# A change to a kernel

A Trainium2 kernel in raw Bass. Each change is traced through the code before it is run; then its result is given, and at the end why.

## The inputs

The reference program's inputs, by name, type and shape:

~~~text
x: float32 [16, 64, 64, 64]
L0_conv_w_theta: float32 [8, 64]
L0_conv_w_phi: float32 [8, 64]
L0_conv_w_g: float32 [32, 64]
L0_conv_w_o: float32 [64, 32]
L0_conv_gamma: float32 []
L1_conv_w_pam1: float32 [64, 64, 3, 3]
L1_conv_bn_pam1_g: float32 [64]
L1_conv_bn_pam1_b: float32 [64]
L1_conv_bn_pam1_m: float32 [64]
L1_conv_bn_pam1_v: float32 [64]
L1_conv_w_cam1: float32 [64, 64, 3, 3]
L1_conv_bn_cam1_g: float32 [64]
L1_conv_bn_cam1_b: float32 [64]
L1_conv_bn_cam1_m: float32 [64]
L1_conv_bn_cam1_v: float32 [64]
L1_conv_w_pam2: float32 [64, 64, 3, 3]
L1_conv_bn_pam2_g: float32 [64]
L1_conv_bn_pam2_b: float32 [64]
L1_conv_bn_pam2_m: float32 [64]
L1_conv_bn_pam2_v: float32 [64]
L1_conv_w_cam2: float32 [64, 64, 3, 3]
L1_conv_bn_cam2_g: float32 [64]
L1_conv_bn_cam2_b: float32 [64]
L1_conv_bn_cam2_m: float32 [64]
L1_conv_bn_cam2_v: float32 [64]
L1_conv_wq: float32 [8, 64]
L1_conv_bq: float32 [8]
L1_conv_wk: float32 [8, 64]
L1_conv_bk: float32 [8]
L1_conv_wv: float32 [64, 64]
L1_conv_bv: float32 [64]
L1_conv_gamma_pa: float32 [1]
L1_conv_gamma_ca: float32 [1]
L1_conv_w_out: float32 [64, 64]
L1_conv_b_out: float32 [64]
~~~

## The kernel

This version passes the check below. Parts that the changes do not touch are left out, as marked.

~~~python
from contextlib import ExitStack
import concourse.bass as bass
from concourse import mybir
ALU = mybir.AluOpType
ACT = mybir.ActivationFunctionType
AX = mybir.AxisListType
F32 = mybir.dt.float32
F32R = mybir.dt.float32r
B, C, H, W = 16, 64, 64, 64
L = H * W
P = 128
CHUNK = 512
NCH = L // CHUNK
ROWS = CHUNK // W
QT = CHUNK // P
HP, WP = H + 2, W + 2
TAPS = 9
C8, C2 = C // 8, C // 2
KEYS = (L // 4, L)
TILES = (KEYS[0] // P, KEYS[1] // P)
TILE_OFF = (0, TILES[0] * NCH)
GROUP = 4
GROUPS = TILES[1] // GROUP
PAIRS = (TILES[0] // 2, TILES[1] // 2)
PAIRS_ALL = (PAIRS[0] + PAIRS[1]) * NCH
TILES_ALL = (TILES[0] + TILES[1]) * NCH
STEPS = 2 * NCH
RING0 = ((0, None), (1, None), (0, 0), (1, 1), (0, 2), (2, None), (1, 3), (0, 4))
UNITS = (4, 5, 4, 5, 5, 4, 4, 1)
FIRST_UNIT = tuple(sum(UNITS[:g]) for g in range(GROUPS + 1))
POST_GROUP = 5
POST_UNIT = FIRST_UNIT[POST_GROUP] + 1
CAM_GROUP = 6
CAM_UNIT = FIRST_UNIT[CAM_GROUP] + 1
NUM_UNIT, LAST_OCT_UNIT, SUM_UNIT, NORM_UNITS, OCT_UNITS = 3, 6, 11, (12, 14, 15, 17), (21, 26)
def plan_ring():
    order, had, plan = [0, 1], {0: None, 1: None, 2: None}, {}
    for u in range(sum(UNITS)):
        if u == FIRST_UNIT[3]:
            order.insert(0, 2)
        for user in ["post"] * (u == POST_UNIT) + ["cam"] * (u == CAM_UNIT) + [u]:
            bank = order.pop(0)
            order.append(bank)
            plan[user] = (bank, had[bank])
            had[bank] = user
    return plan
RING = plan_ring()
(BN1_G, BN1_B, BN1_M, BN1_V, BN2_G, BN2_B, BN2_M, BN2_V, B_QK, B_V, B_OUT, GAMMA0, GAMMA_PA, GAMMA_CA,
 MASK_HALF, MASK_QK) = range(16)
NCOL = 16
def build(nc, x, cols, ident, w_in0, w_o0, w_qk, w_v, w_c1, w_c2p, w_c2c, w_out, out):
    ctx = ExitStack()
    with ctx:
        def sb(name, shape, dt=F32):
            return ctx.enter_context(nc.sbuf_tensor(name, shape, dt))
        def sem(name):
            return ctx.enter_context(nc.semaphore(name))
        work = ctx.enter_context(nc.psum_tensor("work", [P, 4, CHUNK], F32))
        ring = ctx.enter_context(nc.psum_tensor("ring", [P, 2, CHUNK], F32))
        acc = ctx.enter_context(nc.psum_tensor("acc", [P, 2, CHUNK], F32))
        col = sb("col", [P, NCOL])
        idn = sb("idn", [P, P])
        neg_idn = sb("neg_idn", [P, P])
        two_idn = sb("two_idn", [P, P])
        wi0 = sb("wi0", [P, P])
        proj_y = sb("proj_y", [P, P])
        proj_p = sb("proj_p", [P, P])
        wqk = sb("wqk", [P, C])
        w1 = sb("w1", [P, 2, TAPS, P], F32R)
        w2p = sb("w2p", [P, TAPS, P], F32R)
        w2c = sb("w2c", [P, TAPS, P], F32R)
        wout = sb("wout", [P, C])
        bn = sb("bn", [P, 2, 6])
        bqk_m = sb("bqk_m", [C, 1])
        bv_g = sb("bv_g", [P, 2])
        x_in = sb("x_in", [P, L])
        y_pad = sb("y_pad", [P, HP, WP], F32R)
        c_pad = sb("c_pad", [P, HP, WP], F32R)
        pc = sb("pc", [P, L])
        pt_ct = sb("pt_ct", [P, TILES[1], 2 * C])
        gt = sb("gt", [P, TILES[0], 2 * C2])
        ones = sb("ones", [P, C])
        keys = sb("keys", [P, L], F32R)
        qall = sb("qall", [C, L])
        qs = sb("qs", [P, 2, CHUNK], F32R)
        pooled = sb("pooled", [P, KEYS[0]])
        probs = sb("probs", [P, 2 * GROUP, CHUNK])
        duos = sb("duos", [P, 2, CHUNK])
        quads = sb("quads", [P, 4, CHUNK])
        octs = sb("octs", [P, 4, CHUNK])
        upper_lower = sb("upper_lower", [P, 2, CHUNK])
        half_num = upper_lower[0:C, 0, :]
        inv_t = upper_lower[0:C, 1, :]
        ostage = upper_lower[C:P, :, :]
        half_sum = sb("half_sum", [C, CHUNK])
        sums = sb("sums", [C, CHUNK])
        wnum = sb("wnum", [P, CHUNK])
        inv_c = sb("inv_c", [P, CHUNK // 32])
        inv = sb("inv", [P, CHUNK])
        mx = sb("mx", [P, 2, QT, 8])
        mx1 = sb("mx1", [P, 2, QT])
        mx_cols = sb("mx_cols", [P, 2, QT, 32])
        coarse = sb("coarse", [P, 2, CHUNK])
        part = sb("part", [P, 2, CHUNK])
        bsum = probs[:, 0:2, :]
        feat = probs[:, 2:4, :]
        en = sb("en", [C, C])
        ex = sb("ex", [C, C])
        attn = sb("attn", [C, 2, C])
        cam_w = sb("cam_w", [P, P])
        st = sb("st", [C, 6])
        wtmp = pc
        consts_in = sem("consts_in")
        consts_ready = sem("consts_ready")
        setup_act = sem("setup_act")
        setup_dve = sem("setup_dve")
        x_loaded = sem("x_loaded")
        in0_ready = sem("in0_ready")
        theta_coarse = sem("theta_coarse")
        in0_used = sem("in0_used")
        phi_coarse = sem("phi_coarse")
        pool_done = sem("pool_done")
        phi_split = sem("phi_split")
        gt_ready = sem("gt_ready")
        gt_copied = sem("gt_copied")
        staged = sem("staged")
        smax_ready = sem("smax_ready")
        max_done = sem("max_done")
        mx_step = sem("mx_step")
        mx_ready = sem("mx_ready")
        row_ready = sem("row_ready")
        row_in = sem("row_in")
        scores_ready = sem("scores_ready")
        exp_done = sem("exp_done")
        probs_used = sem("probs_used")
        duo_ready = sem("duo_ready")
        quad_ready = sem("quad_ready")
        oct_ready = sem("oct_ready")
        ones_done = sem("ones_done")
        num_half = sem("num_half")
        sum_half = sem("sum_half")
        num_taken = sem("num_taken")
        sum_taken = sem("sum_taken")
        norm_step = sem("norm_step")
        u_ready = sem("u_ready")
        post_ready = sem("post_ready")
        post_coarse = sem("post_coarse")
        post_split = sem("post_split")
        conv1_ready = sem("conv1_ready")
        pc_ready = sem("pc_ready")
        tr_ready = sem("tr_ready")
        tr_copied = sem("tr_copied")
        energy_ready = sem("energy_ready")
        cam_step = sem("cam_step")
        cam_exp = sem("cam_exp")
        attn_ready = sem("attn_ready")
        attn_t_ready = sem("attn_t_ready")
        cam_w_ready = sem("cam_w_ready")
        qk_ready = sem("qk_ready")
        qk_coarse = sem("qk_coarse")
        qk_split = sem("qk_split")
        cam_ready = sem("cam_ready")
        cam_coarse = sem("cam_coarse")
        cam_split = sem("cam_split")
        conv2_ready = sem("conv2_ready")
        part_ready = sem("part_ready")
        branch_sum = sem("branch_sum")
        feat_ready = sem("feat_ready")
        out_ready = sem("out_ready")
        out_staged = sem("out_staged")
        out_stored = [sem(f"out_stored{i}") for i in range(2)]
        def tile_no(b, layer, c, u):
            return b * TILES_ALL + c * TILES[layer] + (layer * NCH * TILES[0] + u)
        def pair_no(b, layer, c, q):
            return b * PAIRS_ALL + c * PAIRS[layer] + (layer * NCH * PAIRS[0] + q)
        def step_no(b, layer, c):
            return b * STEPS + (c + NCH * layer)
        def chunk(c):
            return bass.ds(c * CHUNK, CHUNK)
        def image_rows(tile, c):
            return tile[:, bass.ds(c * ROWS + 1, ROWS), 1:1 + W]
        def chunk_loop(eng, step, before, after):
            for c in range(before):
                step(c, c % 2)
            with eng.Fori(0, (NCH - before - after) // 2) as turn:
                for k in range(2):
                    step(turn * 2 + (before + k), (before + k) % 2)
            for c in range(NCH - after, NCH):
                step(c, c % 2)
        def post_out(layer, c, odd):
            if layer == 0:
                return acc[:, 1 - odd, :]
            return ring[:, 1, :] if is_last(c) else ring_bank("post")
        def ring_bank(user):
            bank = RING[user][0]
            return ring[:, bank, :] if bank < 2 else acc[:, 1, :]
        def ring_bank0(u, par):
            bank = RING0[u][0]
            return ring[:, bank, :] if bank < 2 else acc[:, 1 - par, :]
        def early(c, n):
            return isinstance(c, int) and c < n
        def is_last(c):
            return isinstance(c, int) and c == NCH - 1
        def settle(eng):
            eng.wait_ge(consts_ready, 1)
        block = ctx.enter_context(nc.Block())
        @block.sync
        def _(sp):
            loads = [(col[:], cols), (idn[:], ident), (two_idn[0:C, 0:C], ident[0:C, 0:C]),
                     (two_idn[0:C, C:P], ident[0:C, 0:C]), (two_idn[C:P, 0:C], ident[0:C, 0:C]),
                     (two_idn[C:P, C:P], ident[0:C, 0:C]), (wi0[0:C, :], w_in0), (proj_y[C:96, :], w_o0),
                     (proj_p[C:P, :], w_v), (wqk[0:C, :], w_qk), (wtmp[:, 0:TAPS * P], w_c1),
                     (wtmp[:, TAPS * P:TAPS * (P + C)], w_c2p), (wtmp[:, TAPS * (P + C):TAPS * 2 * P], w_c2c),
                     (wout[:], w_out), (proj_y[0:C, 0:C], ident[0:C, 0:C]), (proj_y[0:C, C:P], ident[0:C, 0:C]),
                     (proj_p[0:C, 0:C], ident[0:C, 0:C]), (proj_p[0:C, C:P], ident[0:C, 0:C])]
            assert len(loads) == N_LOADS
            for dst, src in loads:
                sp.dma_start(dst, src).then_inc(consts_in, 16)
            for s in out_stored:
                sp.sem_inc(s, 16)
            sp.dma_start(x_in[0:C, :], x[0]).then_inc(x_loaded, 16)
            def store(b, c, par):
                sp.wait_ge(out_staged, b * NCH + (c + 1 + 2))
                sp.dma_start(out_view(b, c), ostage[:, par, :]).then_inc(out_stored[par], 16)
            def out_view(b, c):
                return out[bass.ds(b, 1), :, chunk(c)].rearrange("o c l -> (o c) l")
            def stores(b):
                chunk_loop(sp, lambda c, par: store(b, c, par), 0, 0)
            with sp.Fori(0, B - 1) as b:
                sp.wait_ge(post_ready, b * STEPS + NCH)
                sp.dma_start(x_in[0:C, :], x[bass.ds(b + 1, 1)].rearrange("o c l -> (o c) l")).then_inc(x_loaded, 16)
                stores(b)
            sp.wait_ge(post_ready, (B - 1) * STEPS + NCH)
            sp.dma_start(x_in[0:C, :], x[B - 1]).then_inc(x_loaded, 16)
            stores(B - 1)
            for s in out_stored:
                sp.wait_ge(s, 16 + B * NCH // 2 * 16)
        @block.gpsimd
        def _(pool):
            pool.sem_inc(quad_ready, 2)
            def quad(b, c, g):
                at = b * (NCH * GROUPS) + (c * GROUPS + g)
                slot = GROUP * (g % 2)
                pool.wait_ge(exp_done, pair_no(b, 1, c, 2 * g + 2 + 2))
                pool.wait_ge(quad_ready, at + 2)
                nc.gpsimd.tensor_tensor(duos[:, :, :], probs[:, slot:slot + 2, :], probs[:, slot + 2:slot + 4, :],
                                        ALU.add).then_inc(duo_ready, 1)
                if g % 2 == 0:
                    pool.wait_ge(oct_ready, b * (NCH * GROUPS // 2) + (c * (GROUPS // 2) + g // 2 + 1))
                pool.wait_ge(duo_ready, at + 1)
                nc.gpsimd.tensor_tensor(quads[:, g % 4, :], duos[:, 0, :], duos[:, 1, :],
                                        ALU.add).then_inc(quad_ready, 1)
            def divide(b, c):
                pool.wait_ge(norm_step, step_no(b, 0, c) * 3 + 3)
                nc.gpsimd.tensor_tensor(x_in[C:96, chunk(c)], sums[C2:C, :], inv[C2:C, :], ALU.mult)\
                    .then_inc(u_ready, 1)
            with pool.Fori(0, B) as b:
                with pool.Fori(0, NCH) as c:
                    divide(b, c)
                with pool.Fori(0, NCH) as c:
                    for g in range(GROUPS):
                        quad(b, c, g)
        @block.tensor
        def _(pe):
            def mm(o, a, r, start=True, stop=True):
                return nc.tensor.matmul(o, a, r, start=start, stop=stop)
            pe.sem_inc(probs_used, 4)
            pe.sem_inc(ones_done, 2)
            pe.sem_inc(out_ready, 2)
            pe.wait_ge(consts_ready, 1)
            def max_unit(b, layer, c, par, u, bank, before=None):
                n = TILES[layer] // QT
                lt, kc = u if isinstance(u, tuple) else (u // n, u % n)
                if before is not None:
                    pe.wait_ge(max_done, tile_no(b, layer, c, before + 1 + 2))
                mm(ring[:, bank, :] if isinstance(bank, int) else bank, qs[:, par, lt * P:(lt + 1) * P],
                   keys[:, kc * CHUNK:(kc + 1) * CHUNK]).then_inc(smax_ready, 1)
            def max_row(b, layer, c, par, bank):
                pe.wait_ge(mx_ready, step_no(b, layer, c) + 1)
                for lt in range(QT):
                    last = mm(ring[0:32, bank, lt * P:(lt + 1) * P], mx_cols[:, par, lt, :], neg_idn[:, :])
                last.then_inc(row_ready, 1)
            def project(b, layer, c, odd):
                pe.wait_ge(u_ready, step_no(b, layer, c) + 1 + 1)
                w, r = (proj_y, x_in) if layer == 0 else (proj_p, pc)
                mm(post_out(layer, c, odd), w[:, :], r[:, chunk(c)]).then_inc(post_ready, 1)
            def score_pair(b, layer, c, par, q):
                pe.wait_ge(exp_done, pair_no(b, layer, c, q + 1))
                for t in (2 * q, 2 * q + 1):
                    last = mm(work[:, t % 4, :], keys[:, t * P:(t + 1) * P], qs[:, par, :])
                last.then_inc(scores_ready, 1)
            def weigh_pair(b, layer, c, par, q):
                pe.wait_ge(exp_done, pair_no(b, layer, c, q + 1 + 2))
                if q == 0 and layer == 0:
                    pe.wait_ge(sum_taken, step_no(b, 0, c) + 1)
                    if not early(c, 2):
                        pe.wait_ge(post_split, step_no(b, 0, c) - 2 + 1)
                if q == 0 and layer == 1:
                    pe.wait_ge(num_taken, b * NCH + (c + 1))
                for t in (2 * q, 2 * q + 1):
                    h = C * (t % 2)
                    w, bank = (gt[:, t, :], par) if layer == 0 else (pt_ct[:, t, 0:C], 0)
                    last = mm(acc[h:h + C, bank, :], w, probs[:, t % 8, :], start=(q == 0),
                              stop=(q == PAIRS[layer] - 1))
                last.then_inc(probs_used, 1)
            def sum_pair(b, c, k):
                pe.wait_ge(oct_ready, b * (NCH * GROUPS // 2) + (c * (GROUPS // 2) + 2 * k + 2 + 2))
                if k == 0:
                    pe.wait_ge(sum_taken, step_no(b, 1, c) + 2)
                for h in range(2):
                    last = mm(acc[C * h:C * h + C, 1, :], ones[:, :], octs[:, 2 * k + h, :], start=(k == 0),
                              stop=(k == 1))
                last.then_inc(ones_done, 1)
            def attend0(b, c, par):
                nxt = not is_last(c)
                def unit(u):
                    if nxt:
                        if u == 5 and not early(c, 1):
                            pe.wait_ge(sum_taken, step_no(b, 0, c) + 2)
                        max_unit(b, 0, c + 1, 1 - par, u, ring_bank0(u, par), RING0[u][1])
                if nxt:
                    pe.wait_ge(staged, step_no(b, 0, c) + 2)
                unit(0)
                pe.wait_ge(row_in, step_no(b, 0, c) + 1)
                score_pair(b, 0, c, par, 0)
                unit(1)
                score_pair(b, 0, c, par, 1)
                unit(2)
                weigh_pair(b, 0, c, par, 0)
                unit(3)
                score_pair(b, 0, c, par, 2)
                unit(4)
# ... lines 333 to 347 left out
            def attend1(b, c, par):
# ... lines 349 to 351 left out
                def ring_free(user):
                    had = RING[user][1]
                    if had == "post" and not before:
                        had = RING["post"][1]
                    if had == "post":
                        pe.wait_ge(post_split, step_no(b, 1, c) + 1)
                    elif had == "cam":
                        pe.wait_ge(cam_split, b * NCH + (c + 1))
                    elif had is not None and nxt:
                        pe.wait_ge(max_done, tile_no(b, 1, c + 1, had + 1 + 2))
                for g in range(GROUPS):
# ... lines 363 to 367 left out
                    def unit():
                        if units:
                            u = units.pop(0)
                            ring_free(u)
                            max_unit(b, 1, c + 1, 1 - par, u, ring_bank(u))
# ... lines 373 to 381 left out
                    if cam:
                        ring_free("cam")
                        mm(ring_bank("cam"), cam_w[:, :], pc[:, chunk(c)]).then_inc(cam_ready, 1)
                    if post or cam:
                        unit()
# ... lines 387 to 409 left out
            def proj0(b, c, par):
                if early(c, 1):
                    pe.wait_ge(x_loaded, b * 16 + 16)
                    pe.wait_ge(num_taken, b * NCH + 1)
                elif early(c, 2):
                    pe.wait_ge(sum_taken, step_no(b, 0, 0) + 2)
                else:
                    pe.wait_ge(in0_used, b * NCH + (c - 1))
                mm(acc[:, par, :], wi0[:, :], x_in[:, chunk(c)]).then_inc(in0_ready, 1)
            def conv1(b, c, between=()):
                if c == 0:
# ... lines 421 to 426 left out
                for i in range(2 * TAPS):
                    half, tap = divmod(i, TAPS)
                    dy, dx = divmod(tap, 3)
                    last = mm(work[:, c % 2, :], w1[:, half, tap, :],
                              y_pad[:, ROWS * c + dy:ROWS * c + dy + ROWS, dx:dx + W],
                              start=(i == 0), stop=(i == 2 * TAPS - 1))
                    if i == 2 * TAPS - 1:
# ... lines 434 to 436 left out
            def transposes(b, c):
                if c == 0:
                    pe.wait_ge(post_split, step_no(b, 0, NCH - 1) + 1)
                if c >= 1:
                    pe.wait_ge(tr_copied, b * NCH + c)
                for i in range(QT):
                    t = QT * c + i
                    last = nc.tensor.transpose(acc[:, 1, i * P:(i + 1) * P], pc[:, t * P:(t + 1) * P], idn[:, :])
                last.then_inc(tr_ready, 1)
            def energy(b, c):
                if c == 0:
                    pe.wait_ge(post_split, step_no(b, 0, NCH) + 1)
                pe.wait_ge(tr_copied, b * NCH + c + 1)
                for i in range(QT):
                    t = QT * c + i
                    ct = pt_ct[:, t, C:2 * C]
                    last = mm(acc[0:C, 0, 0:C], ct, ct, start=(t == 0), stop=(t == TILES[1] - 1))
                if c == NCH - 1:
                    last.then_inc(energy_ready, 1)
            def query_key(b, c):
                pe.wait_ge(pc_ready, b * NCH + c + 1)
                if c >= 2:
                    pe.wait_ge(qk_split, b * NCH + (c - 1))
                mm(work[0:C, 2 + c % 2, :], wqk[:, :], pc[:, chunk(c)]).then_inc(qk_ready, 1)
            def conv2(b, c, par):
                if early(c, 1):
                    pe.wait_ge(cam_split, b * NCH + NCH)
                    pe.wait_ge(post_split, step_no(b, 1, NCH - 1) + 1)
                pe.wait_ge(branch_sum, b * NCH + (c + 1))
                for k, (pad, w) in enumerate(((y_pad, w2p), (c_pad, w2c))):
                    for tap in range(TAPS):
                        dy, dx = divmod(tap, 3)
# ... lines 469 to 483 left out
            def out_project(b, c, par):
                pe.wait_ge(feat_ready, b * NCH + (c + 1 + 2))
                pe.wait_ge(out_staged, b * NCH + (c + 1))
                mm(ring[0:C, par, :], wout[:, :], feat[:, par, :]).then_inc(out_ready, 1)
# ... lines 488 to 494 left out
                if output:
                    pe.wait_ge(max_done, tile_no(b, 0, 0, QT + 2))
                    output()
                for t in range(TILES[0]):
                    last = nc.tensor.transpose(acc[:, 0, t * 32:(t + 1) * 32], pooled[96:P, t * P:(t + 1) * P],
                                               idn[96:P, 96:P])
                last.then_inc(gt_ready, 1)
                for u in range(QT, TILES[0]):
                    if u == QT + 1 and output:
                        pe.wait_ge(out_staged, b * NCH + 2)
                    max_unit(b, 0, 0, 0, (u % QT, u // QT), u % 2, u - 2)
                max_row(b, 0, 0, 0, 1)
                pe.wait_ge(gt_copied, b + 1)
            chunk_loop(pe, lambda c, par: proj0(0, c, par), 2, 0)
            start0(0)
            with pe.Fori(0, B) as b:
                chunk_loop(pe, lambda c, par: attend0(b, c, par), 2, 2)
                conv1(b, 0)
                pe.wait_ge(sum_taken, step_no(b, 0, NCH) + 2)
                project(b, 0, NCH - 2, 0)
                def first_unit(kc, lt):
                    u = kc * QT + lt
                    if u == 0:
                        pe.wait_ge(staged, step_no(b, 1, 0) + 1)
                    if lt == 0:
                        pe.wait_ge(qk_split, b * NCH + (kc + 1))
                    max_unit(b, 1, 0, 0, (lt, kc), u % 2, u - 2 if u >= 2 else None)
                for c in range(1, NCH + 2):
                    units = [lambda kc=c - 2, lt=lt: first_unit(kc, lt) for lt in range(QT)] if c >= 2 else []
                    if c < NCH:
                        conv1(b, c, units[:3])
                        for unit in units[3:]:
                            unit()
                        units = []
                    if c == NCH:
                        query_key(b, c - 1)
                        units.pop(0)()
                        units.pop(0)()
                    if c >= 2:
                        energy(b, c - 2)
                    if c < NCH:
                        query_key(b, c - 1)
                    if c <= NCH:
                        transposes(b, c - 1)
                    for unit in units:
                        unit()
                    if c == 1:
                        project(b, 0, NCH - 1, 1)
                max_row(b, 1, 0, 0, 1)
                chunk_loop(pe, lambda c, par: attend1(b, c, par), 1, 1)
                weigh_pair(b, 1, NCH - 1, 1, 2 * GROUPS - 1)
                chunk_loop(pe, lambda c, par: conv2(b, c, par), 2, 0)
                start0(b + 1, lambda: out_project(b, NCH - 1, 1))
        @block.scalar
        def _(act):
            def affine(o, i, scale=1.0, bias=0.0):
                return nc.scalar.activation(o, i, ACT.Identity, bias=bias, scale=scale)
            act.sem_inc(exp_done, 2)
            act.sem_inc(feat_ready, 2)
            act.wait_ge(setup_dve, 1)
            for k in range(2):
                nc.scalar.activation(bn[:, k, 1:2], bn[:, k, 0:1], ACT.Sqrt).then_inc(setup_act, 1)
            act.wait_ge(consts_ready, 1)
            def stage(b, layer, c, par):
                nc.scalar.copy(qs[0:C, par, :], qall[:, chunk(c)]).then_inc(staged, 1)
            def copy_num(b, c):
                act.wait_ge(probs_used, pair_no(b, 1, c + 1, 4))
                act.wait_ge(num_taken, b * NCH + (c + 1))
                nc.scalar.copy(half_num[:, :], acc[C:P, 0, :]).then_inc(num_half, 1)
            def copy_sum(b, layer, c, par):
                if layer == 0:
                    act.wait_ge(probs_used, pair_no(b, 0, c + 1, 4))
                else:
                    act.wait_ge(ones_done, b * (NCH * 2) + (c * 2 + 2 + 2))
                act.wait_ge(sum_taken, step_no(b, layer, c) + 2)
                nc.scalar.copy(half_sum[:, :], acc[C:P, par if layer == 0 else 1, :]).then_inc(sum_half, 1)
            def split_post(b, layer, c, odd):
                act.wait_ge(post_ready, step_no(b, layer, c) + 1)
                act.wait_ge(post_split, step_no(b, layer, c) + 1)
                affine(coarse[:, 0, :].bitcast(F32R), post_out(layer, c, odd), scale=col[:, MASK_HALF:MASK_HALF + 1],
                       bias=bv_g[:, 1:2] if layer else 0.0).then_inc(post_coarse, 1)
            def row(b, layer, c, par, bank):
                act.wait_ge(row_ready, step_no(b, layer, c) + 1)
                nc.scalar.copy(qs[32:C, par, :], ring[0:32, bank, :]).then_inc(row_in, 1)
            def exponentials(b, layer, c, q):
                act.wait_ge(scores_ready, pair_no(b, layer, c, q + 1))
                act.wait_ge(probs_used, pair_no(b, layer, c, q + 1))
                if layer == 1 and q % 2 == 0:
                    act.wait_ge(quad_ready, b * (NCH * GROUPS) + (c * GROUPS + q // 2 + 1))
                s = 2 * q
                nc.scalar.activation(probs[:, s % 8:s % 8 + 2, :], work[:, s % 4:s % 4 + 2, :],
                                     ACT.Exp).then_inc(exp_done, 1)
            def attend0(b, c, par):
                if not is_last(c):
                    stage(b, 0, c + 1, 1 - par)
                row(b, 0, c, par, 1)
                exponentials(b, 0, c, 0)
                if not early(c, 1):
                    copy_sum(b, 0, c - 1, 1 - par)
                exponentials(b, 0, c, 1)
                exponentials(b, 0, c, 2)
                exponentials(b, 0, c, 3)
                if not early(c, 2):
                    split_post(b, 0, c - 2, par)
            def attend1(b, c, par):
                before = not early(c, 1)
                if before:
                    if not is_last(c):
                        stage(b, 1, c + 1, 1 - par)
                    row(b, 1, c, par, 1)
                for g in range(GROUPS):
                    exponentials(b, 1, c, 2 * g)
                    if before:
                        if g == 2:
                            copy_sum(b, 1, c - 1, 1 - par)
                        if g == POST_GROUP:
                            split_post(b, 1, c - 1, 1 - par)
                    if g == CAM_GROUP:
                        act.wait_ge(cam_ready, b * NCH + (c + 1))
                        if before:
                            act.wait_ge(cam_split, b * NCH + c)
                        else:
                            act.wait_ge(qk_split, b * NCH + NCH)
                        affine(coarse[:, 1, :].bitcast(F32R), ring_bank("cam"),
                               scale=col[:, MASK_HALF:MASK_HALF + 1]).then_inc(cam_coarse, 1)
# ... lines 620 to 638 left out
            def conv1_out(b, c):
                act.wait_ge(conv1_ready, b * NCH + c + 1)
                nc.scalar.activation(pc[:, chunk(c)], work[:, c % 2, :], ACT.Relu, bias=bn[:, 0, 5:6],
                                     scale=bn[:, 0, 4:5]).then_inc(pc_ready, 1)
            def qk_out(b, c):
                act.wait_ge(qk_ready, b * NCH + c + 1)
                if c >= 2:
                    act.wait_ge(qk_split, b * NCH + (c - 1))
                affine(coarse[0:C, c % 2, :].bitcast(F32R), work[0:C, 2 + c % 2, :],
                       scale=col[0:C, MASK_QK:MASK_QK + 1], bias=bqk_m[:, :]).then_inc(qk_coarse, 1)
            def conv2_out(b, c, par):
                if not early(c, 1):
                    features(b, c - 1, 1 - par)
                act.wait_ge(conv2_ready, b * NCH + (c + 1))
                act.wait_ge(branch_sum, b * NCH + (c + 1))
                nc.scalar.copy(part[0:C, par, :], work[C:P, par, :])
                nc.scalar.copy(part[C:P, par, :], work[0:C, 2 + par, :]).then_inc(part_ready, 1)
                if early(c, 1):
                    copy_sum(b, 1, NCH - 1, 1)
                elif early(c, 2):
                    act.wait_ge(phi_split, b * NCH + (NCH + 1))
                    split_post(b, 1, NCH - 1, 1)
                in0(b + 1, c, par)
            def features(b, c, par):
                act.wait_ge(branch_sum, b * NCH + (c + 1 + 2))
                act.wait_ge(out_ready, b * NCH + (c + 1))
                nc.scalar.activation(feat[:, par, :], bsum[:, par, :], ACT.Relu, bias=bn[:, 1, 5:6],
                                     scale=bn[:, 1, 4:5]).then_inc(feat_ready, 1)
            def start0(b):
                act.wait_ge(in0_used, b * NCH + NCH)
            chunk_loop(act, lambda c, par: in0(0, c, par), 2, 0)
            start0(0)
            with act.Fori(0, B) as b:
                chunk_loop(act, lambda c, par: attend0(b, c, par), 2, 2)
                copy_sum(b, 0, NCH - 1, 1)
                conv1_out(b, 0)
                split_post(b, 0, NCH - 2, 0)
                conv1_out(b, 1)
                act.wait_ge(post_split, step_no(b, 0, NCH - 1) + 1)
                qk_out(b, 0)
                act.wait_ge(qk_split, b * NCH + 1)
                stage(b, 1, 0, 0)
                split_post(b, 0, NCH - 1, 1)
                act.wait_ge(post_split, step_no(b, 0, NCH) + 1)
                for c in range(2, NCH + 1):
                    if c < NCH:
                        conv1_out(b, c)
                    qk_out(b, c - 1)
                act.wait_ge(cam_step, b * 5 + 4)
                nc.scalar.activation(ex[:, :], en[:, :], ACT.Exp, bias=st[:, 2:3],
                                     accum_out=st[:, 3:4]).then_inc(cam_exp, 1)
                stage(b, 1, 1, 1)
                row(b, 1, 0, 0, 1)
                chunk_loop(act, lambda c, par: attend1(b, c, par), 1, 1)
                copy_num(b, NCH - 1)
                chunk_loop(act, lambda c, par: conv2_out(b, c, par), 2, 0)
                start0(b + 1)
                features(b, NCH - 1, 1)
        @block.vector
        def _(dve):
            v = nc.vector
            dve.sem_inc(max_done, 2)
            dve.sem_inc(num_taken, 1)
            dve.sem_inc(u_ready, 1)
            dve.sem_inc(oct_ready, 2)
            dve.sem_inc(sum_taken, 2)
            dve.sem_inc(post_split, 1)
            dve.sem_inc(branch_sum, 2)
            dve.sem_inc(out_staged, 2)
            dve.wait_ge(consts_in, 16 * N_LOADS)
            n_setup = 0
            def link(ins):
                nonlocal n_setup
                n_setup += 1
                ins.then_inc(setup_dve, 1)
                dve.wait_ge(setup_dve, n_setup)
            for k, (g, bb, m, var) in enumerate(((BN1_G, BN1_B, BN1_M, BN1_V), (BN2_G, BN2_B, BN2_M, BN2_V))):
                ins = v.tensor_scalar(bn[:, k, 0:1], col[:, var:var + 1], 1e-5, None, ALU.add)
            link(ins)
            dve.wait_ge(setup_act, 2)
            for k, (g, bb, m, var) in enumerate(((BN1_G, BN1_B, BN1_M, BN1_V), (BN2_G, BN2_B, BN2_M, BN2_V))):
                q = [bn[:, k, i:i + 1] for i in range(6)]
                link(v.reciprocal(q[2], q[1]))
                link(v.tensor_tensor(q[3], q[0], q[2], ALU.mult))
                link(v.tensor_tensor(q[3], q[3], q[1], ALU.add))
                link(v.tensor_scalar(q[3], q[3], 0.5, None, ALU.mult))
                link(v.reciprocal(q[2], q[3]))
                link(v.tensor_tensor(q[4], q[2], col[:, g:g + 1], ALU.mult))
                link(v.tensor_tensor(q[3], q[4], col[:, m:m + 1], ALU.mult))
                link(v.tensor_tensor(q[5], col[:, bb:bb + 1], q[3], ALU.subtract))
            v.tensor_scalar(neg_idn[:], idn[:], -1.0, None, ALU.mult)
            v.tensor_scalar(proj_y[C:96, :], proj_y[C:96, :], col[C:96, GAMMA0:GAMMA0 + 1], None, ALU.mult)
            v.tensor_scalar(proj_p[C:P, :], proj_p[C:P, :], col[C:P, GAMMA_PA:GAMMA_PA + 1], None, ALU.mult)
            link(v.tensor_tensor(bv_g[:, 0:1], col[:, B_V:B_V + 1], col[:, GAMMA_PA:GAMMA_PA + 1], ALU.mult))
            v.tensor_tensor(bv_g[:, 1:2], bv_g[:, 0:1], col[:, MASK_HALF:MASK_HALF + 1], ALU.mult)
            v.tensor_tensor(bqk_m[:, :], col[0:C, B_QK:B_QK + 1], col[0:C, MASK_QK:MASK_QK + 1], ALU.mult)
            c1 = wtmp[:, 0:TAPS * P].rearrange("p (t m) -> p t m", t=TAPS)
            link(v.tensor_copy(w1[:, 0, :, :], c1))
            link(v.tensor_tensor(w1[:, 1, :, :], c1, w1[:, 0, :, :].bitcast(F32), ALU.subtract))
            for w, off, hi in ((w2p, TAPS * P, 0), (w2c, TAPS * (P + C), 1)):
                src = wtmp[:, off:off + TAPS * C].rearrange("p (t m) -> p t m", t=TAPS)
                a, f = w[:, :, hi * C:(hi + 1) * C], w[:, :, (1 - hi) * C:(2 - hi) * C]
                link(v.tensor_copy(a, src))
                link(v.tensor_tensor(f, src, a.bitcast(F32), ALU.subtract))
            v.memset(y_pad[:].bitcast(F32), 0.0)
            v.memset(c_pad[:].bitcast(F32), 0.0)
            v.memset(keys[:, :].bitcast(F32), 0.0)
            for t in (x_in[C:P, :], qs[:, :, :].bitcast(F32), mx_cols[:, :, :, :], wi0[C:P, :], wqk[C:P, :], qall[32:C, :],
                      proj_y[96:P, :], cam_w[0:C, :]):
                v.memset(t, 0.0)
            v.memset(ones[:, :], 1.0)
            link(v.memset(gt[:, :, 0:C2], 1.0))
            v.memset(keys[32:34, :].bitcast(F32), 1.0).then_inc(consts_ready, 1)
            def take_max(b, layer, c, par, u, bank):
                n = TILES[layer] // QT
                lt, kc = u if isinstance(u, tuple) else (u // n, u % n)
                if isinstance(u, tuple):
                    u = kc * QT + lt
                dve.wait_ge(smax_ready, tile_no(b, layer, c, u + 1))
                v.tensor_reduce(mx[:, par, lt, kc:kc + 1], ring[:, bank, :] if isinstance(bank, int) else bank, AX.X, ALU.max).then_inc(max_done, 1)
            def finish_max(b, layer, c, par):
                n = TILES[layer] // QT
                at = step_no(b, layer, c) * 2
                dve.wait_ge(max_done, tile_no(b, layer, c + 1, 2))
                v.tensor_reduce(mx1[:, par, :], mx[:, par, :, 0:n], AX.X, ALU.max).then_inc(mx_step, 1)
                dve.wait_ge(mx_step, at + 1)
                v.tensor_copy(mx_cols[:, par, :, 0].bitcast(F32R), mx1[:, par, :]).then_inc(mx_step, 1)
                dve.wait_ge(mx_step, at + 2)
                v.tensor_tensor(mx_cols[:, par, :, 1], mx1[:, par, :], mx_cols[:, par, :, 0],
                                ALU.subtract).then_inc(mx_ready, 1)
            def add_quads(b, c, j):
                dve.wait_ge(quad_ready, b * (NCH * GROUPS) + (c * GROUPS + 2 * j + 2 + 2))
                if j % 2 == 0:
                    dve.wait_ge(ones_done, b * (NCH * 2) + (c * 2 + j // 2 + 1))
                q = 2 * j % 4
                v.tensor_tensor(octs[:, j, :], quads[:, q, :], quads[:, q + 1, :], ALU.add).then_inc(oct_ready, 1)
            def take_num(b, c):
                dve.wait_ge(num_half, b * NCH + (c + 1))
                dve.wait_ge(u_ready, step_no(b, 1, c) + 1)
                v.tensor_tensor(wnum[C:P, :], acc[0:C, 0, :], half_num[:, :], ALU.add).then_inc(num_taken, 1)
            def take_sum(b, layer, c, par):
                dve.wait_ge(sum_half, step_no(b, layer, c) + 1)
                dve.wait_ge(u_ready, step_no(b, layer, c) + 1)
                v.tensor_tensor(sums[:, :], acc[0:C, par if layer == 0 else 1, :], half_sum[:, :],
                                ALU.add).then_inc(sum_taken, 1)
            def normalise(b, layer, c, stages=(0, 1, 2, 3)):
                n = (C2, C)[layer]
                lo, hi = n, 2 * n
                at = step_no(b, layer, c) * 3
                if 0 in stages:
                    dve.wait_ge(sum_taken, step_no(b, layer, c) + 1 + 2)
                    v.transpose(inv_t[0:n, :], sums[0:n, :]).then_inc(norm_step, 1)
                if 1 in stages:
                    dve.wait_ge(norm_step, at + 1)
                    v.reciprocal(inv_c[lo:hi, :], inv_t[0:n, 0:CHUNK:32]).then_inc(norm_step, 1)
                if 2 in stages:
                    dve.wait_ge(norm_step, at + 2)
                    v.transpose(inv[lo:hi, :].rearrange("p (a b) -> p a b", b=32),
                                inv_c[lo:hi, :].unsqueeze(2).to_broadcast([n, CHUNK // 32, 32])).then_inc(norm_step, 1)
                if 3 in stages and layer == 1:
                    dve.wait_ge(norm_step, at + 3)
                    dve.wait_ge(num_taken, b * NCH + (c + 1 + 1))
                    v.tensor_tensor(pc[C:P, chunk(c)], wnum[lo:hi, :], inv[lo:hi, :], ALU.mult).then_inc(u_ready, 1)
            def split_post(b, layer, c, odd):
                dve.wait_ge(post_coarse, step_no(b, layer, c) + 1)
                o = image_rows(y_pad, c)
                i, g = (a.rearrange("p (r w) -> p r w", w=W) for a in (post_out(layer, c, odd), coarse[:, 0, :]))
                if layer == 0:
                    v.tensor_tensor(o, i, g, ALU.subtract).then_inc(post_split, 1)
                else:
                    v.scalar_tensor_tensor(out=o, in0=i, scalar=bv_g[:, 0:1], in1=g, op0=ALU.add,
                                           op1=ALU.subtract).then_inc(post_split, 1)
            def attend0(b, c, par):
                nxt = not is_last(c)
                def units(*us):
                    for u in us:
                        if nxt:
                            take_max(b, 0, c + 1, 1 - par, u, ring_bank0(u, par))
                def before(stage):
                    if not early(c, 2):
                        normalise(b, 0, c - 2, (stage,))
# ... lines 820 to 833 left out
            def attend1(b, c, par):
                nxt, before = not is_last(c), not early(c, 1)
                for u in range(FIRST_UNIT[GROUPS]):
# ... lines 837 to 852 left out
                    elif u == NUM_UNIT:
                        dve.wait_ge(attn_t_ready, b + 1)
                        v.tensor_tensor(cam_w[C:P, :], acc[C:P, 1, 0:P], two_idn[C:P, :], ALU.add)\
                            .then_inc(cam_w_ready, 1)
                    if u == CAM_UNIT:
                        dve.wait_ge(cam_coarse, b * NCH + (c + 1))
                        v.tensor_tensor(image_rows(c_pad, c), ring_bank("cam").rearrange("p (r w) -> p r w", w=W),
                                        coarse[:, 1, :].rearrange("p (r w) -> p r w", w=W),
                                        ALU.subtract).then_inc(cam_split, 1)
# ... lines 862 to 880 left out
            def stage_out(b, c, par):
                dve.wait_ge(out_ready, b * NCH + (c + 1 + 2))
                dve.wait_ge(out_stored[par], b * (8 * NCH) + (c * 8 + (8 if par else 16)) )
                v.tensor_scalar(ostage[:, par, :], ring[0:C, par, :], col[0:C, B_OUT:B_OUT + 1], None,
                                ALU.add).then_inc(out_staged, 1)
            def in0(b, c, par):
                dve.wait_ge(in0_ready, b * NCH + (c + 1))
                v.tensor_reduce(pooled[C:P, bass.ds(c * P, P)].rearrange("p (a k) -> p a k", a=ROWS // 2),
                                acc[C:P, par, :].rearrange("p (a r k q) -> p a k r q", a=ROWS // 2, r=2, q=2),
                                AX.XY, ALU.max).then_inc(pool_done, 1)
                dve.wait_ge(theta_coarse, b * NCH + (c + 1))
                v.tensor_tensor(qall[0:32, chunk(c)].bitcast(F32R), acc[0:32, par, :], coarse[0:32, par, :],
                                ALU.subtract).then_inc(in0_used, 1)
                dve.wait_ge(phi_coarse, b * NCH + (c + 1))
                v.tensor_tensor(keys[0:32, bass.ds(c * P, P)], pooled[C:96, bass.ds(c * P, P)],
                                coarse[C:96, par, 0:P], ALU.subtract).then_inc(phi_split, 1)
            def start0(b, output=None):
                for u in range(TILES[0]):
                    if u == QT and output:
                        output()
                    take_max(b, 0, 0, 0, (u % QT, u // QT), u % 2)
                finish_max(b, 0, 0, 0)
                dve.wait_ge(gt_ready, b + 1)
                v.tensor_copy(gt[:, :, C2:2 * C2], acc[:, 0, 0:TILES[0] * 32].rearrange("p (t c) -> p t c", c=32))\
                    .then_inc(gt_copied, 1)
            chunk_loop(dve, lambda c, par: in0(0, c, par), 2, 0)
            start0(0)
            with dve.Fori(0, B) as b:
# ... lines 909 to 913 left out
                def qk_out(c):
                    dve.wait_ge(qk_coarse, b * NCH + c + 1)
                    for o, r in ((qall[0:32, chunk(c)].bitcast(F32R), slice(0, 32)), (keys[0:32, chunk(c)], slice(32, C))):
                        last = v.scalar_tensor_tensor(out=o, in0=work[r, 2 + c % 2, :], scalar=col[r, B_QK:B_QK + 1],
                                                      in1=coarse[r, c % 2, :], op0=ALU.add, op1=ALU.subtract)
                    last.then_inc(qk_split, 1)
                def transposed(c):
                    dve.wait_ge(tr_ready, b * NCH + c + 1)
                    v.tensor_copy(pt_ct[:, QT * c:QT * (c + 1), :],
                                  acc[:, 1, :].rearrange("p (t c) -> p t c", t=QT)).then_inc(tr_copied, 1)
# ... lines 924 to 960 left out
N_LOADS = 18
def kernel(**inputs):
# ... lines 963 to 967 left out
    def l1(name):
        return g["L1_conv_" + name]
    zero = np.zeros((C, 32), f)
    w_in0 = np.concatenate([np.tile(g["L0_conv_w_theta"].T, (1, 4)), zero, np.tile(g["L0_conv_w_phi"].T, (1, 4)),
                            g["L0_conv_w_g"].T], axis=1)
    w_o0 = np.tile(g["L0_conv_w_o"].T, (1, 2))
    w_qk = np.concatenate([np.tile(l1("wq").T, (1, 4)), np.tile(l1("wk").T, (1, 4))], axis=1)
    w_v = np.tile(l1("wv").T, (1, 2))
    def taps(w):
        return w.transpose(1, 2, 3, 0).reshape(C, TAPS, C)
    w_c1 = np.tile(np.concatenate([taps(l1("w_pam1")), taps(l1("w_cam1"))], axis=2), (2, 1, 1)).reshape(P, TAPS * P)
    w_c2p = np.tile(taps(l1("w_pam2")), (2, 1, 1)).reshape(P, TAPS * C)
    w_c2c = np.tile(taps(l1("w_cam2")), (2, 1, 1)).reshape(P, TAPS * C)
    w_out = np.tile(l1("w_out").T, (2, 1))
# ... lines 982 to 985 left out
    cols[:C, B_QK] = np.concatenate([np.tile(l1("bq"), 4), np.tile(l1("bk"), 4)])
    cols[:, B_V] = np.tile(l1("bv"), 2)
# ... lines 988 to 1000 left out
    args = [nc.dram_tensor(k, a.shape, mybir.dt.from_np(a.dtype), kind="ExternalInput").ap() for k, a in arrays.items()]
    args.append(nc.dram_tensor("out_0", (B, C, L), F32, kind="ExternalOutput").ap())
# ... lines 1003 to 1006 left out
~~~

## The check

Each version is built for the chip and then run in the instruction-level simulator with its race detector on. The run must end, and the outputs must be finite and agree with the reference within bounds. A version can fail by a data race, a semaphore race, a deadlock, NaN or inf, wrong values, a read of memory that it has not written, or a refusal by the build. The simulator fills memory that was never written with NaN and refuses most reads of bytes that still belong to an earlier tile. The race detector takes semaphore waits and drains, with what follows from them, as order. Queue order serves between TensorE's matmuls and transposes, except in the row-tile case below; on another engine it does not order a compute instruction's write after an earlier compute instruction's read, whatever the distance. It also counts as data races, when nothing orders them, two engines on one PSUM bank and 32-partition quadrant, reads included; two matmuls from different row tiles of one tiling mode into one bank and quadrant; and two Pool instructions in which different Q7 cores both read or both write the same 16 partitions, the cores being counted from each operand's start partition. A wait on an engine's compute instruction covers its earlier compute instructions. Most reads of SBUF or PSUM bytes last written under another tensor's name are refused, padding included.

## Change 1, to the kernel above

~~~diff
--- before.py
+++ after.py
@@ -112,6 +112,8 @@
         wtmp = pc
         consts_in = sem("consts_in")
         consts_ready = sem("consts_ready")
+        keys_zero = sem("keys_zero")
+        y_zero = sem("y_zero")
         setup_act = sem("setup_act")
         setup_dve = sem("setup_dve")
         x_loaded = sem("x_loaded")
@@ -202,7 +204,7 @@
         def is_last(c):
             return isinstance(c, int) and c == NCH - 1
         def settle(eng):
-            eng.wait_ge(consts_ready, 1)
+            eng.wait_ge(consts_ready, 2)
         block = ctx.enter_context(nc.Block())
         @block.sync
         def _(sp):
@@ -238,6 +240,9 @@
         @block.gpsimd
         def _(pool):
             pool.sem_inc(quad_ready, 2)
+            nc.gpsimd.memset(y_pad[:].bitcast(F32), 0.0).then_inc(y_zero, 1)
+            pool.wait_ge(y_zero, 1)
+            nc.gpsimd.memset(c_pad[:].bitcast(F32), 0.0).then_inc(consts_ready, 1)
             def quad(b, c, g):
                 at = b * (NCH * GROUPS) + (c * GROUPS + g)
                 slot = GROUP * (g % 2)
@@ -267,7 +272,7 @@
             pe.sem_inc(probs_used, 4)
             pe.sem_inc(ones_done, 2)
             pe.sem_inc(out_ready, 2)
-            pe.wait_ge(consts_ready, 1)
+            pe.wait_ge(consts_ready, 2)
             def max_unit(b, layer, c, par, u, bank, before=None):
                 n = TILES[layer] // QT
                 lt, kc = u if isinstance(u, tuple) else (u // n, u % n)
@@ -554,7 +559,7 @@
             act.wait_ge(setup_dve, 1)
             for k in range(2):
                 nc.scalar.activation(bn[:, k, 1:2], bn[:, k, 0:1], ACT.Sqrt).then_inc(setup_act, 1)
-            act.wait_ge(consts_ready, 1)
+            act.wait_ge(consts_ready, 2)
             def stage(b, layer, c, par):
                 nc.scalar.copy(qs[0:C, par, :], qall[:, chunk(c)]).then_inc(staged, 1)
             def copy_num(b, c):
@@ -705,6 +710,15 @@
             dve.sem_inc(post_split, 1)
             dve.sem_inc(branch_sum, 2)
             dve.sem_inc(out_staged, 2)
+            v.memset(keys[:, :].bitcast(F32), 0.0).then_inc(keys_zero, 1)
+            for t in (x_in[C:P, :], qs[:, :, :].bitcast(F32), mx_cols[:, :, :, :], wi0[C:P, :], wqk[C:P, :],
+                      proj_y[96:P, :], cam_w[0:C, :], qall[32:C, :]):
+                v.memset(t, 0.0)
+            v.memset(ones[:, :], 1.0)
+            v.memset(gt[:, :, 0:C2], 1.0)
+            dve.wait_ge(keys_zero, 1)
+            v.memset(keys[32:34, :].bitcast(F32), 1.0).then_inc(keys_zero, 1)
+            dve.wait_ge(keys_zero, 2)
             dve.wait_ge(consts_in, 16 * N_LOADS)
             n_setup = 0
             def link(ins):
@@ -740,15 +754,7 @@
                 a, f = w[:, :, hi * C:(hi + 1) * C], w[:, :, (1 - hi) * C:(2 - hi) * C]
                 link(v.tensor_copy(a, src))
                 link(v.tensor_tensor(f, src, a.bitcast(F32), ALU.subtract))
-            v.memset(y_pad[:].bitcast(F32), 0.0)
-            v.memset(c_pad[:].bitcast(F32), 0.0)
-            v.memset(keys[:, :].bitcast(F32), 0.0)
-            for t in (x_in[C:P, :], qs[:, :, :].bitcast(F32), mx_cols[:, :, :, :], wi0[C:P, :], wqk[C:P, :], qall[32:C, :],
-                      proj_y[96:P, :], cam_w[0:C, :]):
-                v.memset(t, 0.0)
-            v.memset(ones[:, :], 1.0)
-            link(v.memset(gt[:, :, 0:C2], 1.0))
-            v.memset(keys[32:34, :].bitcast(F32), 1.0).then_inc(consts_ready, 1)
+            dve.sem_inc(consts_ready, 1)
             def take_max(b, layer, c, par, u, bank):
                 n = TILES[layer] // QT
                 lt, kc = u if isinstance(u, tuple) else (u // n, u % n)
~~~

### Trace

1. Hunks in order.
 - Semaphores `keys_zero` and `y_zero` are created.
 - `settle` waits `consts_ready` for 2 instead of 1.
 - Pool gains memsets of `y_pad` (increments `y_zero`) and `c_pad` (increments `consts_ready`), with a wait on `y_zero` between them.
 - The PE start waits `consts_ready` for 2.
 - The ACT start, after its two Sqrt activations, waits `consts_ready` for 2.
 - DVE clears `keys`, `x_in[C:P]`, `qs`, `mx_cols`, `wi0[C:P]`, `wqk[C:P]`, `proj_y[96:P]`, `cam_w[0:C]`, `qall[32:C]`, then sets `ones`, `gt[:, :, 0:C2]` and `keys[32:34]`, all before the wait on `consts_in`.
 - The old memset block is removed, and `dve.sem_inc(consts_ready, 1)` stands in for the increment on the old `keys[32:34]` memset.

2. Count of `consts_ready`. The increments are one from `nc.gpsimd.memset(c_pad...)` and one from `dve.sem_inc(consts_ready, 1)`. Both stand outside every `Fori`, so the total is 2. Can a wait be met by one increment without the other? The waits printed ask for 2: PE, ACT and `settle`. With a total of exactly 2, both must have arrived, and their order does not matter. No printed line still waits for 1. Calls of `settle` are in left-out lines, but its body is printed and asks for 2, which is reachable for any caller placed after the increments of its own engine.

3. Does the DVE `sem_inc` fire too early? The Trainium skill's PSUM page warns that a sequencer-only increment waits only for dispatch of earlier engine work, not its completion. The previous DVE work is the loop over `(w2p, ...)`, `(w2c, ...)`, whose last call is `link(v.tensor_tensor(f, src, a.bitcast(F32), ALU.subtract))`. `link` puts an increment on that instruction and then runs `dve.wait_ge(setup_dve, n_setup)`. The sequencer therefore stands at the wait until that last tensor_tensor has completed, and only then reaches `sem_inc`. A wait on an engine's compute instruction covers its earlier compute instructions, so the unlinked `bqk_m`, `bv_g[:, 1:2]`, `neg_idn`, `proj_y`, `proj_p` writes are covered too, and so are the early memsets. The increment carries all of DVE's setup.

4. `setup_dve` arithmetic. Calls of `link` now are: 1 for the epsilon add, 16 in the two batch-norm rounds, 1 for `bv_g[:, 0:1]`, 2 for `w1`, and 4 for the second convolution weights, 24 in all. The removed `link(v.memset(gt...))` would have been number 25. `n_setup` is counted by the same function, so each wait equals the increments issued so far. ACT's `act.wait_ge(setup_dve, 1)` still means the epsilon add: the new memsets increment `keys_zero`, not `setup_dve`. The Sqrt activations therefore still read a written `bn[:, k, 0:1]`.

5. Waits lost with the removed block. The `link` on the `gt` memset ordered the full `keys` memset before the overlapping `keys[32:34]` memset. In the new text the full memset increments `keys_zero` to 1, `dve.wait_ge(keys_zero, 1)` stands before the partial one, and that one raises it to 2, followed by a wait for 2. The two writes of rows 32 and 33 are ordered, and the final values are ones. One engine only increments this semaphore, with one value per wait.

6. Do the early memsets collide with the loads in flight? They now run before `dve.wait_ge(consts_in, 16 * N_LOADS)`, so every load into the same tensor needs disjoint partitions:
 - `wi0`: load 0 to 63, memset 64 to 127.
 - `wqk`: load 0 to 63, memset 64 to 127.
 - `proj_y`: loads 64 to 95 and 0 to 63, memset 96 to 127.
 - `x_in`: the image goes to 0 to 63, memset 64 to 127.
 - `keys`, `qs`, `mx_cols`, `cam_w`, `qall`, `ones` and `gt` are destinations of no load.
 - `wtmp` is `pc`, which no memset touches.

 The lists `loads` and the memset tuple share no byte.

7. Does a later DVE setup instruction write over memset bytes? `proj_y[C:96]` is scaled in partitions 64 to 95, beside the cleared 96 to 127. `w1`, `w2p`, `w2c`, `bn`, `bv_g`, `bqk_m` and `neg_idn` are not cleared. There is no overlap, and `dve.wait_ge(keys_zero, 2)` has completed all memsets anyway.

8. Is every buffer still written? The removed names are `y_pad`, `c_pad`, `keys`, `x_in[C:P]`, `qs`, `mx_cols`, `wi0[C:P]`, `wqk[C:P]`, `qall[32:C]`, `proj_y[96:P]`, `cam_w[0:C]`, `ones`, `gt`, `keys[32:34]`. The first two reappear on Pool, the other twelve on DVE, with the same slices and values. No uninitialised read arises.

9. Pool operands. `y_pad[:].bitcast(F32)` is SBUF, 128 partitions by 66 × 66 = 4356 four-byte elements, start partition 0. `memset` is among GPSIMD's operations in the Trainium skill's GPSIMD page, and no PSUM is involved. Could the two memsets race across Q7 cores? They write different tensors, both from partition 0, so core k serves the same 16 partitions of each; `pool.wait_ge(y_zero, 1)` orders them besides. The next Pool instruction is `divide`, writing `x_in[C:96]`, unrelated to the pads.

10. First DVE write into the pads, which Pool has cleared. `split_post` writes `image_rows(y_pad, c)` after `dve.wait_ge(post_coarse, ...)`. That increment comes from ACT, which passed `act.wait_ge(consts_ready, 2)` before it; the chain Pool memset, ACT wait, ACT activation, DVE wait holds for the first chunk c = 0 and every later one. `c_pad` is written after `cam_coarse`, also ACT's, also after that wait. The DVE itself need not wait on `consts_ready`. PE reads of `y_pad` in `conv1` come after PE's own wait for 2.

11. Pool's first touch of DVE-cleared bytes is `x_in[C:96, chunk(c)]` in `divide`. It waits `norm_step` at 3 for the first chunk, an increment by a DVE instruction long after the memsets complete. The PE reads of `x_in` in `proj0` follow `consts_ready` at 2. ACT's writes to `qs` in `stage` and `row` likewise follow it, as do DVE's to `keys[0:32]`, which also have `keys_zero` at 2 behind them.

12. Can the new waits form a cycle? Pool waits only on its own `y_zero` before its increment. DVE waits on `keys_zero` (its own), `consts_in` (Sync, unconditional loads) and `setup_act` at 2; ACT produces that before its own `consts_ready` wait, needing only `setup_dve` at 1. Neither producer waits for `consts_ready`. Startup proceeds.

13. DVE neighbours. The added instructions are memsets, with no SBUF inputs, so they cannot be the two-quadrant instruction that the skill's VectorE page describes as hanging. They share ports with Pool's memsets at worst, which costs only time.

14. Weighing. No fault was found. The riskiest new access is DVE's `split_post` into a `y_pad` that Pool cleared without a direct wait; `act.wait_ge(consts_ready, 2)` ahead of ACT's `post_coarse` closes it. Next is the bare `dve.sem_inc`, closed by the `setup_dve` wait inside the last `link`. The forecast is that the version passes.

Verdict before the run: it passes the check (chance of passing: 93 in 100).

### Result

The version passed the check.

## Why change 1 passed

A near version failed with a data race:

~~~text
RaceCondition: Serialization hazard (Pool instruction with Q7 core 2 writing SBUF partitions 32-47 then Pool instruction with Q7 core 0 writing SBUF partitions 32-47): the earlier instruction is Pool instruction #5 and engine Pool is only synchronized with Pool instructions through #4 when the current instruction issues; two Q7 cores both reading, or both writing, the same 16 SBUF partitions at the same time can corrupt data and hang the Pool engine (seen on trn2 hardware). Make the Pool engine wait for the earlier instruction's completion before it issues the current one.
Earlier instruction:
I-169 :  PL Memset out=[dt.float32@y_pad_set:[[4356, 128], [1, 4356]]] mode=Const constant=0 
[cut]
~~~

From that version to this one:

~~~diff
--- before.py
+++ after.py
@@ -114,4 +114,5 @@
         consts_ready = sem("consts_ready")
         keys_zero = sem("keys_zero")
+        y_zero = sem("y_zero")
         setup_act = sem("setup_act")
         setup_dve = sem("setup_dve")
@@ -240,6 +241,6 @@
         def _(pool):
             pool.sem_inc(quad_ready, 2)
-            nc.gpsimd.memset(y_pad[:].bitcast(F32), 0.0)
-            nc.gpsimd.memset(qall[32:C, :], 0.0)
+            nc.gpsimd.memset(y_pad[:].bitcast(F32), 0.0).then_inc(y_zero, 1)
+            pool.wait_ge(y_zero, 1)
             nc.gpsimd.memset(c_pad[:].bitcast(F32), 0.0).then_inc(consts_ready, 1)
             def quad(b, c, g):
@@ -712,5 +713,5 @@
             v.memset(keys[:, :].bitcast(F32), 0.0).then_inc(keys_zero, 1)
             for t in (x_in[C:P, :], qs[:, :, :].bitcast(F32), mx_cols[:, :, :, :], wi0[C:P, :], wqk[C:P, :],
-                      proj_y[96:P, :], cam_w[0:C, :]):
+                      proj_y[96:P, :], cam_w[0:C, :], qall[32:C, :]):
                 v.memset(t, 0.0)
             v.memset(ones[:, :], 1.0)
~~~

The riskiest place is the pair of Pool memsets. By the check and the message, two Pool instructions in which different Q7 cores write the same 16 partitions need a completion wait between them. The cores are counted from each operand's start partition.

In the near version `nc.gpsimd.memset(y_pad[:].bitcast(F32), 0.0)` starts at partition 0, so core 2 writes 32-47. The next line, `nc.gpsimd.memset(qall[32:C, :], 0.0)`, starts at 32, so its core 0 writes 32-47. No wait stood between them. The message prints I-169 on `y_pad` as the earlier instruction; the later one is cut, likely the `qall` memset. Different tensors do not help.

Here `qall[32:C, :]` is cleared in the DVE list. The two Pool memsets left both start at 0, so each core keeps its own partitions, and `pool.wait_ge(y_zero, 1)` orders them as well. Equal starts alone likely suffice; not run without that wait.

The next Pool write, `x_in[C:96, chunk(c)]`, starts at 64: its core 0 meets the partitions of core 4 of the `c_pad` memset. `pool.wait_ge(norm_step, step_no(b, 0, c) * 3 + 3)` follows DVE and ACT work that came after `act.wait_ge(consts_ready, 2)`, so it is ordered. In the kernel before the change DVE cleared all of these.

On a chip. No chip run of this version is shown, and a pass in the simulator leaves that open.

The trace in hindsight. The forecast was right. Step 9 decided it: both memsets start at partition 0, and `y_zero` orders them.

Step 9 is false where it calls the next write, `x_in[C:96]`, "unrelated to the pads". Its start is 64, so cores 0 and 1 write 64-79 and 80-95, which cores 4 and 5 write in the `c_pad` memset. What orders them is the `norm_step` wait, which step 11 names only for DVE-cleared bytes, with the ACT wait of step 10.

The count of 24 `link` calls and the twelve DVE slices recount correctly. The pass settles, for the simulator, the bare `dve.sem_inc` and the `consts_ready` total of 2. No step rests on left-out lines beyond the callers of `settle` in step 2.

To carry over. When memsets move to the Pool engine, compare the start partitions of each Pool instruction with those of the later ones, across different tensors too: where different Q7 cores would both read or both write the same 16 partitions, a wait covering the earlier one's completion or an explicit drain must stand between them.
